# A change to a kernel

A Trainium2 kernel in raw Bass. Each change is traced through the code before it is run; then its result is given, and at the end why.

## The inputs

From the reference program:

~~~python
kernel_name = 'mk_gps_d1_gnn_r8_1a441d'
~~~

The reference program's inputs, by name, type and shape:

~~~text
x: float32 [6250, 256]
src: int32 [100000]
dst: int32 [100000]
L0_gnn_weight: float32 [256, 256]
L0_gnn_attn_l: float32 [4, 64]
L0_gnn_attn_r: float32 [4, 64]
L0_mix_w_qkv: float32 [1536, 256]
L0_mix_w_out: float32 [256, 512]
L0_mix_b_out: float32 [256]
L0_ffn_router_w1: float32 [256, 128]
L0_ffn_router_b1: float32 [128]
L0_ffn_router_w2: float32 [128, 6]
L0_ffn_router_b2: float32 [6]
L0_ffn_expert_w1: float32 [6, 256, 256]
L0_ffn_expert_b1: float32 [6, 256]
L0_ffn_expert_w2: float32 [6, 256, 256]
L0_ffn_expert_b2: float32 [6, 256]
L0_ffn_expert_w3: float32 [6, 256, 256]
L0_ffn_expert_b3: float32 [6, 256]
~~~

## The kernel

This version passes the check below. Parts that the changes do not touch are left out, as marked.

~~~python
import concourse.bass as bass
from concourse import mybir
from contextlib import ExitStack
FP32 = mybir.dt.float32
FP32R = mybir.dt.float32r
I32 = mybir.dt.int32
ALU = mybir.AluOpType
ACT = mybir.ActivationFunctionType
AX = mybir.AxisListType
N, D = 6250, 256
GH, GC = 4, 64
MH, MC = 8, 64
MI = MH * MC
E, F, RH = 6, 256, 128
EPS = 1e-5
P = 125
# ... lines 17 to 19 left out
KC = D // 128
AHEAD = 7
HALF = G // 2
Q = 10
GROUPS = T // Q
H = Q // 2
IN_G = 16 * 2 * H
# ... lines 27 to 53 stand in the diff
    with ctx:
        def sb(name, shape, dt=FP32):
            return ctx.enter_context(nc.sbuf_tensor(name, shape, dt))
        def sem(name):
            return ctx.enter_context(nc.semaphore(name))
        xt_tab = nc.dram_tensor("xt_tab", (N, XTW), FP32, kind="Internal").ap()
        al_tab = nc.dram_tensor("al_tab", (N, GH), FP32, kind="Internal").ap()
        tab0 = nc.dram_tensor("tab0", (E * REG + S, ROW), FP32, kind="Internal").ap()
        tab1 = nc.dram_tensor("tab1", (E * REG + S, ROW1), FP32, kind="Internal").ap()
        ident = sb("ident", [128, 128])
# ... lines 64 to 68 left out
        wkv_h, wkv_l = sb("wkv_h", [128, KC, 2 * MI], FP32R), sb("wkv_l", [128, KC, 2 * MI], FP32R)
        wg_h, wg_l = sb("wg_h", [128, KC, GW], FP32R), sb("wg_l", [128, KC, GW], FP32R)
        wq_sb = sb("wq_sb", [128, MI // 128, D])
        woT_sb = sb("woT_sb", [128, MI // 128, D])
        mix_w = sb("mix_w", [128, KC, D])
        rw1_sb = sb("rw1_sb", [128, KC, RH])
        rb1_sb = sb("rb1_sb", [RH, 1])
# ... lines 76 to 94 stand in the diff
        rs = sb("rs", [P, G])
        nmr = sb("nmr", [P, G])
        rs_all, nmr_all = sb("rs_all", [P, T + G]), sb("nmr_all", [P, T + G])
        work = sb("work", [128, 6 * MI])
        kv_raw = arena[:, 0:KC * 2 * MI].rearrange("p (c n) -> p c n", c=KC)
        g_at = KC * 2 * MI
# ... lines 101 to 125 left out
        idx_s, idx_d = sb("idx_s", [P, 2, H], I32), sb("idx_d", [P, 2, H], I32)
        lg = sb("lg", [P, 4, Q, EP])
        oh = sb("oh", [P, Q, 2, EP], FP32R)
        rk = sb("rk", [P, Q, 2, EP])
        tw = sb("tw", [P, 8, Q])
        posf = sb("posf", [P, Q, 2])
# ... lines 132 to 138 stand in the diff
        ntl = sb("ntl", [1, 2, EP])
        free = xring[:, :, :].rearrange("p g n -> p (g n)")
        ge_at = 2 * EP * NM
        gn_at = ge_at + 2 * NTT * E
        ncmp = free[0:1, 0:ge_at].rearrange("p (k e m) -> p k e m", k=2, e=EP)
        ends = sb("ends", [1, 2, EP])
        jj = sb("jj", [1, NTT])
        ge = free[0:1, ge_at:gn_at].rearrange("p (k j e) -> p k j e", k=2, j=NTT)
# ... lines 147 to 159 stand in the diff
        d_ps = ctx.enter_context(nc.psum_tensor("d_ps", [128, 512], FP32))
        def half_t(bank):
            return bank[:, 0:KC * 128].rearrange("p (c n) -> p c n", c=KC)
        ma_ps = [kv_ps[0][:, 0:512], kv_ps[0][:, 512:1024]]
# ... lines 164 to 171 stand in the diff
        centred, kvh_done = sem("centred"), sem("kvh_done")
        split_h, split_l = sem("split_h"), sem("split_l")
        bs_done, ag_done, sd_done, fin_done = sem("bs_done"), sem("ag_done"), sem("sd_done"), sem("fin_done")
        xn_ready, pt_ready, xh_ready, xl_ready = sem("xn_ready"), sem("pt_ready"), sem("xh_ready"), sem("xl_ready")
        k_ready, v_ready, xt_ready = sem("k_ready"), sem("v_ready"), sem("xt_ready")
        sqk_done, sqv_done, red_done, sse_done = sem("sqk_done"), sem("sqv_done"), sem("red_done"), sem("sse_done")
        pr_done, sr_done, rc_done = sem("pr_done"), sem("sr_done"), sem("rc_done")
        ks_ready, xts_done, dots_done = sem("ks_ready"), sem("xts_done"), sem("dots_done")
        xt_out = [sem(f"xt_out{h}") for h in range(2)]
        dT_done, a_done, as_done, m_done, mw_done = (sem("dT_done"), sem("a_done"), sem("as_done"),
                                                     sem("m_done"), sem("mw_done"))
        idx_done = sem("idx_done")
        g_in = [sem(f"g_in{b}") for b in range(2)]
        al_step, al_ready, ex_done = sem("al_step"), sem("al_ready"), sem("ex_done")
        xn1_done, t1_done, xT1_done, ma_done = sem("xn1_done"), sem("t1_done"), sem("xT1_done"), sem("ma_done")
        gp_done, gt_done, y2_done, x2_done = sem("gp_done"), sem("gt_done"), sem("y2_done"), sem("x2_done")
        bs2_done, ag2_done, sd2_done, fin2_done = sem("bs2_done"), sem("ag2_done"), sem("sd2_done"), sem("fin2_done")
        xn2_done, t2_done, xT2_done = sem("xn2_done"), sem("t2_done"), sem("xT2_done")
        rh_done, rhT_done, lg_done = sem("rh_done"), sem("rhT_done"), sem("lg_done")
        step_done, lgx_ready, ex2_done, d_ready, ex3_done = (sem("step_done"), sem("lgx_ready"), sem("ex2_done"),
                                                        sem("d_ready"), sem("ex3_done"))
        oh_ready, rk_done, row_ready = sem("oh_ready"), sem("rk_done"), sem("row_ready")
        sc_out = [sem(f"sc_out{g}") for g in range(Q)]
# ... lines 195 to 203 stand in the diff
        al_t = al_tab.rearrange("(p t) n -> p t n", t=T)
        W1, W2, RAW = 16 * 4, 16 * 12, 16 * 3
        def groups(engine, step):
            step(0, None, 0)
            with engine.Fori(0, GROUPS // 2) as it:
                step(it * 2 + 1, it * 2, 1)
                step(it * 2 + 2, it * 2 + 1, 0)
# ... lines 211 to 221 stand in the diff
            def chunks(w):
                return w.rearrange("(c p) n -> p c n", p=128)
            ev = [w.rearrange("e (c p) n -> e p c n", p=128) for w in (ew1, ew2, ew3)]
            def expert(at):
                for layer in range(3):
                    wide = weight_in[:, layer * LW:(layer + 1) * LW].rearrange("p (c n) -> p c n", c=KC)
                    sp.dma_start(wide, ev[layer][at, :, :, :].rearrange("a p c n -> (a p) c n")).then_inc(raw_in, 16)
            for g in range(G):
                if g == 2:
                    sp.dma_start(kv_raw, chunks(w_kv)).then_inc(w1_in, 16)
                    sp.dma_start(wg_raw[:, :, 0:D], chunks(w_g)).then_inc(w1_in, 16)
                    for s, a in enumerate((a_r, a_l)):
                        sp.dma_start(att_bc[:, s, :], a.rearrange("h c -> (h c)").partition_broadcast(128)).then_inc(w1_in, 16)
                sp.dma_start(xring[:, g, :], x_t[:, g, :]).then_inc(x_in[g], 16)
            expert(slice(0, 1))
            sp.dma_start(src_all[:, :], src[0:N].rearrange("(p t) -> p t", t=T)).then_inc(w2_in, 16)
            sp.dma_start(dst_all[:, :], dst[0:N].rearrange("(p t) -> p t", t=T)).then_inc(w2_in, 16)
            sp.dma_start(wq_sb[:, :, :], chunks(w_q)).then_inc(w2_in, 16)
            sp.dma_start(woT_sb[:, :, :], chunks(w_oT)).then_inc(w2_in, 16)
            sp.dma_start(bo_sb, b_out.partition_broadcast(33)).then_inc(w2_in, 16)
            sp.dma_start(rw1_sb[:, :, :], chunks(rw1)).then_inc(w2_in, 16)
# ... lines 243 to 251 stand in the diff
                    sp.dma_start(xring[:, g, :], x_t[:, at(g), :].rearrange("p a n -> p (a n)")).then_inc(x_in[g], 16)
                    if g == 3:
                        sp.wait_ge(split_l, it + 1)
# ... lines 255 to 258 left out
            def store(it, h):
                lo = HALF * h
                sp.wait_ge(xts_done, it * G + (1 + lo + HALF))
                sp.dma_start(xt_t[:, bass.ds(it * G + lo, HALF), :], xts[:, lo:lo + HALF, 0:XTW]).then_inc(xt_out[h], 16)
# ... lines 263 to 277 left out
            def fill_up(k):
                tab = (tab0, tab1)[k]
                rows = skip_rows[:, ROW1 - tab.shape[1]:ROW1]
                if k == 1:
                    sp.dma_start(tab[E * REG:E * REG + S, :], rows).then_inc(fill_out[k], 16)
                sp.load(end_regs, fill[0:1, k, 0:E])
                for reg in end_regs:
                    end = sp.snap(reg, min_val=0, max_val=(E - 1) * REG + N)
                    sp.dma_start(tab[bass.ds(end, S), :], rows).then_inc(fill_out[k], 16)
            fill_up(0)
            sp.wait_ge(tab_done, 1)
# ... lines 289 to 318 stand in the diff
                pool.memset(buf[:, :, :, :].bitcast(FP32), 0.0).then_inc(x_zero, 1)
            pool.memset(ident[:, :], 0.0).then_inc(pool_c, 1)
            pool.memset(tri[:, :].bitcast(FP32), 0.0).then_inc(pool_c, 1)
# ... lines 322 to 339 left out
            part = -(-S // Q)
            pool.wait_ge(pool_c, 12)
            for g in range(Q):
                lo, hi = g * part, min(g * part + part, S)
                pool.dma_start(tab0[E * REG + lo:E * REG + hi, :], skip_rows[lo:hi, D:ROW1]).then_inc(sc_out[g], 16)
            def wait_alone(semaphore, value):
                value = pool.to_reg(value)
                pool.wait_ge(pool_c, 1)
                pool.wait_ge(semaphore, value)
# ... lines 349 to 354 left out
            def gathers(n, b, at, turn):
# ... lines 356 to 362 left out
                for g in range(H):
                    pool.indirect_dma_start(out=alg[:, b, g, :], out_offset=None, in_=al_tab,
                                            in_offset=bass.IndirectOffsetOnAxis(ap=idx_s[:, b, g:g + 1], axis=0)
                                            ).then_inc(g_in[b], 16)
                    pool.indirect_dma_start(out=xtg[:, b, g, :], out_offset=None, in_=xt_tab,
                                            in_offset=bass.IndirectOffsetOnAxis(ap=idx_d[:, b, g:g + 1], axis=0)
# ... lines 369 to 376 left out
            pool.wait_ge(w2_in, W2)
            for b in range(2):
                gathers(b, b, slice(b * H, b * H + H), None)
            with pool.Fori(0, 2) as it:
                for b in range(2):
                    gathers(it * 2 + (2 + b), b, bass.ds(it * Q + (2 + b) * H, H), it)
            for n in range(GROUPS):
                scatters(n, n % 2)
                if n + 3 < GROUPS:
# ... lines 386 to 407 stand in the diff
            def stdev(h, value):
                lo = HALF * h
                act.wait_ge(ag_done, value)
                act.activation(sd[:, lo:lo + HALF], mv[:, lo:lo + HALF, 1], ACT.Sqrt, bias=eps_sb[0:P, 0:1]).then_inc(sd_done, 1)
            def upper(b):
                act.activation(x_h[:, b, :, 0:P], half_t(pt[b])[:, :, 0:P], ACT.Copy).then_inc(xh_ready, 1)
# ... lines 414 to 416 left out
            act.wait_ge(prep, PREP_EPS)
# ... lines 418 to 447 left out
            act.activation(a_sb, kv_ps[0][:, :].rearrange("p (b n) -> p b n", b=MI // 128), ACT.Copy,
                           scale=1.0 / N).then_inc(as_done, 1)
            act.wait_ge(m_done, 1)
            act.activation(mix_w[:, :, :], pt[0][:, :].rearrange("p (c n) -> p c n", c=KC), ACT.Copy).then_inc(mw_done, 1)
            def normal1(a, g):
# ... lines 453 to 456 left out
                act.activation(xn[:, g % 2, :], xring[:, j, :], ACT.Identity, bias=nmr_all[:, bass.ds(n, 1)],
                               scale=rs_all[:, bass.ds(n, 1)]).then_inc(xn1_done, 1)
# ... lines 459 to 465 left out
            def step(a, b, p):
                def softmax(h):
                    act.wait_ge(al_ready, a * 2 + (h + 1))
                    act.activation(al[:, 2, :, :], al[:, 1, :, :], ACT.Exp).then_inc(ex_done, 1)
                if b is not None:
                    act.wait_ge(ag2_done, b * Q + Q)
                    act.activation(sd[:, :], mv[:, :, 1], ACT.Sqrt, bias=eps_sb[0:P, 0:1]).then_inc(sd2_done, 1)
                if a is not None:
                    softmax(0)
                def normal2(g):
                    if g >= 2:
                        act.wait_ge(t2_done, b * Q + (g - 1))
                    act.activation(xnr[:, g % 2, :], xr[1 - p][:, g, 0:D], ACT.Identity,
                                   bias=xr[1 - p][:, g, C_NMR:C_NMR + 1],
                                   scale=xr[1 - p][:, g, C_R:C_R + 1]).then_inc(xn2_done, 1)
                def hidden(g):
                    act.wait_ge(rh_done, b * Q + (g + 1))
                    act.activation(rhT[:, g % 2, :], rh_ps[g % 2][:, 0:P], ACT.Relu, bias=rb1_sb[:, 0:1]).then_inc(rhT_done, 1)
                if b is not None:
                    act.wait_ge(fin2_done, b * 2 + 2)
                    normal2(0)
                for g in range(Q):
                    if a is not None:
                        upper1(a, g + 1)
                        normal1(a, g + 2)
                        if g == H - 1:
                            softmax(1)
                    if b is not None:
                        for q in B_TILES[g]:
                            if q + 1 < Q:
                                normal2(q + 1)
                            act.wait_ge(t2_done, b * Q + (q + 1))
                            act.activation(xTr[:, q % 2, :, 0:P], half_t(pt[1])[:, :, 0:P], ACT.Copy).then_inc(xT2_done, 1)
                            if q > 0:
                                hidden(q - 1)
                if b is not None:
                    hidden(Q - 1)
                    act.wait_ge(lgx_ready, b + 1)
                    act.activation(lg[:, 2, :, :], lg[:, 1, :, :], ACT.Exp).then_inc(ex2_done, 1)
# ... lines 505 to 542 stand in the diff
            def link(ins):
                done[0] += 1
                ins.then_inc(prep, 1)
                dve.wait_ge(prep, done[0])
# ... lines 547 to 549 left out
            def wait_alone(semaphore, value):
                value = dve.to_reg(value)
                dve.wait_ge(prep, 1)
                dve.wait_ge(semaphore, value)
# ... lines 554 to 556 left out
            def finish(h, n, at):
                lo = HALF * h
                part = slice(lo, lo + HALF)
# ... lines 560 to 566 left out
            def normal(j, b):
                dve.tensor_scalar(xn[:, b, :], xring[:, j, :], rs[:, j:j + 1], nmr[:, j:j + 1],
                                  ALU.mult, ALU.add).then_inc(xn_ready, 1)
# ... lines 570 to 582 left out
            for half in range(2):
# ... lines 584 to 588 left out
                for c in range(KC):
                    last = dve.tensor_tensor(kv_v[:, c, :, :], kv_v[:, c, :, :], mean_v[:, c, :].unsqueeze(2).to_broadcast([128, MH, MC]), ALU.add)
# ... lines 591 to 593 left out
            for s in range(2):
                link(dve.tensor_tensor(att_pr, wg_raw[:, :, 0:D], att_bc[:, s, :].unsqueeze(1).to_broadcast([128, KC, D]), ALU.mult))
                last = dve.reduce_sum(wg_raw[:, :, D + GH * s:D + GH * (s + 1)], att_pr.rearrange("p c (h n) -> p c h n", n=GC), axis=AX.X)
# ... lines 597 to 609 left out
            def prepare():
                dve.wait_ge(split_l, E)
                link(dve.memset(bo_hl[:, :].bitcast(FP32), 0.0))
                link(dve.memset(sel_hl[:, :].bitcast(FP32), 0.0))
                for q in (0, 32):
                    link(dve.memset(sel_hl[q:q + 1, :].bitcast(FP32), 1.0))
                dve.wait_ge(w2_in, W2)
# ... lines 617 to 622 stand in the diff
                dve.wait_ge(pool_c, 12)
                link(dve.tensor_copy(base[0:1, :, :], ebase[0:1, :, :]))
                assert done[0] == PREP_2, done[0]
            with dve.Fori(0, ITERS) as it:
# ... lines 627 to 666 left out
            def step(a, b, p):
                if b is not None:
                    row = xr[1 - p]
                    dve.wait_ge(sd2_done, b + 1)
                    dve.reciprocal(row[:, :, C_R], sd[:, :]).then_inc(fin2_done, 1)
                    dve.wait_ge(fin2_done, b * 2 + 1)
                    dve.scalar_tensor_tensor(row[:, :, C_NMR], mv[:, :, 0], -1.0, row[:, :, C_R], ALU.mult, ALU.mult).then_inc(fin2_done, 1)
                if a is not None:
                    sums(a, p)
                if b is not None:
                    route(b, 1 - p)
# ... lines 678 to 734 left out
            def route(b, p):
                row = xr[p]
                n = [0]
                def link(ins):
                    n[0] += 1
                    ins.then_inc(step_done, 1)
                    dve.wait_ge(step_done, b * R_STEPS + n[0])
# ... lines 742 to 796 left out
            for k in range(2):
# ... lines 798 to 800 left out
                tlink(dve.reduce_sum(tf[:, 1, k, :], gn[:, k, :, :], axis=AX.X))
                tlink(dve.tensor_tensor(tf[:, 2, k, :], jj[:, :], tf[:, 1, k, :], ALU.subtract))
                tlink(dve.tensor_scalar(tf[:, 3, k, :], ge[:, k, :, E - 1], -1.0, 1.0, ALU.mult, ALU.add))
                tlink(dve.tensor_tensor(tf[:, 4, k, :], tf[:, 2, k, :], tf[:, 3, k, :], ALU.mult))
                tlink(dve.tensor_scalar(tf[:, 5, k, :], tf[:, 4, k, :], float(S), None, ALU.mult))
# ... lines 806 to 842 stand in the diff
                for c in range(KC):
                    last = pe.transpose(half_t(bank)[:, c, 0:p], rows[:, c * 128:(c + 1) * 128], ident[0:p, 0:p])
                return last
            def product(outp, lane, w_h, w_l, xl, ready):
                for c in range(KC):
                    pe.matmul(outp, x_h[:, lane, c, :], w_h(c), start=c == 0, stop=False)
                    pe.matmul(outp, x_h[:, lane, c, :], w_l(c), start=False, stop=False)
                if ready is not None:
                    pe.wait_ge(xl, ready)
                for c in range(KC):
                    last = pe.matmul(outp, x_l[:, lane, c, :], w_h(c), start=False, stop=c == KC - 1)
                return last
# ... lines 855 to 860 left out
            def dots(b):
                for q in range(MI // 128):
                    at = slice(q * 128, (q + 1) * 128)
                    last = pe.matmul(d_ps[:, at], vs[:, b, at], ks[:, b, at], start=False, stop=False, skip_group_check=True)
# ... lines 865 to 885 left out
            for q in range(MI // 128):
                last = pe.matmul(kv_ps[0][:, q * D:(q + 1) * D], dotsT[:, q, :], woT_sb[:, q, :], start=True, stop=True)
# ... lines 888 to 890 left out
            for c in range(KC):
                for q in range(MI // 128):
                    last = pe.matmul(pt[0][:, c * D:(c + 1) * D], wq_sb[:, q, c * 128:(c + 1) * 128], a_sb[:, q, :],
# ... lines 894 to 903 left out
            def mix(a, g):
# ... lines 905 to 910 left out
                for c in range(KC):
                    last = pe.matmul(out_ps, xT[:, b, c, 0:P], mix_w[:, c, :], start=False, stop=c == KC - 1)
# ... lines 913 to 916 left out
            def step(a, b, p):
                def t2(g):
                    pe.wait_ge(xn2_done, b * Q + (g + 1))
                    if g > 0:
                        pe.wait_ge(xT2_done, b * Q + g)
                    transpose(pt[1], xnr[:, g % 2, :], P).then_inc(t2_done, 1)
                def hidden(g):
                    pe.wait_ge(xT2_done, b * Q + (g + 1))
                    for c in range(KC):
                        last = pe.matmul(rh_ps[g % 2][:, 0:P], rw1_sb[:, c, :], xTr[:, g % 2, c, 0:P], start=c == 0, stop=c == KC - 1)
                    last.then_inc(rh_done, 1)
                def logits(g):
                    pe.wait_ge(rhT_done, b * Q + (g + 1))
                    pe.matmul(lg_ps[:, g, :], rhT[:, g % 2, :], rw2_sb[:, :], start=False, stop=g == Q - 1,
                              skip_group_check=True).then_inc(lg_done, 1)
                if b is not None:
                    t2(0)
                    pe.matmul(lg_ps, ones[0:1, 0:P].bitcast(FP32), rb2_sb[0:1, :].unsqueeze(1).to_broadcast([1, Q, EP]), start=True, stop=False,
                              skip_group_check=True)
                for g in range(Q):
                    if a is not None:
                        mix(a, g + 1)
                        t1(a, g + 2)
                    if b is not None:
                        for q in B_TILES[g]:
                            if q + 1 < Q:
                                t2(q + 1)
                            hidden(q)
                            if q > 0:
                                logits(q - 1)
                if b is not None:
                    logits(Q - 1)
                    pe.wait_ge(oh_ready, b + 1)
                    pe.matmul(rk_ps, tri[:, :], oh[:, :, :, :], start=True, stop=False, skip_group_check=True)
                    pe.matmul(rk_ps, ones[:, :].bitcast(FP32), base[:, :, :].unsqueeze(1).to_broadcast([P, Q, 2, EP]), start=False, stop=False,
                              skip_group_check=True)
                    for g in range(Q - 1):
                        last = pe.matmul(rk_ps[:, g + 1:Q, :, :], ones[:, :],
                                         oh[:, g, :, :].unsqueeze(1).to_broadcast([P, Q - 1 - g, 2, EP]),
                                         start=False, stop=g == Q - 2, skip_group_check=True)
                    last.then_inc(rk_done, 1)
            groups(pe, step)
            pe.wait_ge(step_done, GROUPS * R_STEPS)
# ... lines 960 to 998 stand in the diff
    from concourse.bass_utils import run_bass_kernel_spmd as run
    wqkv = np.asarray(inputs["L0_mix_w_qkv"])
# ... lines 1001 to 1021 left out
~~~

## The check

Each version is built for the chip and then run in the instruction-level simulator with its race detector on. The run must end, and the outputs must be finite and agree with the reference within bounds. A version can fail by a data race, a semaphore race, a deadlock, NaN or inf, wrong values, a read of memory that it has not written, or a refusal by the build. The simulator fills memory that was never written with NaN and refuses most reads of bytes that still belong to an earlier tile.

## Change 1, to the kernel above

~~~diff
--- before.py
+++ after.py
@@ -27,27 +27,23 @@
 XTW = D + GH
 GW = D + 2 * GH
 S = 128
+HB = 2
 REG = N + S
 EP = 8
 NT = (N + E * (S - 1)) // S
-LEAD = 3
-U = 9
+PAIRS = NT // HB
+U = 7
+U1 = 5
+EL = 3
 ROW = D + 6
 C_NMR, C_R, C_W, C_TOK, C_POS = D, D + 1, D + 2, D + 4, D + 5
 ROW1 = D + ROW
 SKIP = 1 << 20
 LW = KC * F
 EW = 3 * LW
-ORDER = [("product", 1, 0), ("transpose", 0, 2), ("product", 1, 1), ("transpose", 1, 0),
-         ("product", 1, 2), ("transpose", 1, 1), ("product", 2, 0), ("transpose", 1, 2),
-         ("product", 2, 1), ("transpose", 2, 0), ("product", 2, 2), ("transpose", 2, 1),
-         ("product", 3, 0), ("transpose", 2, 2), ("product", 3, 1), ("transpose", 0, 0),
-         ("product", 3, 2), ("transpose", 0, 1)]
-NORMAL_AFTER = [(1, 0), (1, 2), (2, 1)]
-WEIGHT_AFTER = [(2, 2), (0, 0), (0, 1)]
 B_TILES = [(0, 1)] + [(g + 1,) for g in range(1, Q - 1)] + [()]
 AL_STEPS, R_STEPS = 6, 20
-PREP_EPS, PREP_W, PREP_2 = 1, 12, 23
+PREP_EPS, PREP_W, PREP_2 = 1, 12, 27
 def gps_layer(nc, x, src, dst, w_kv, w_q, w_oT, b_out, w_g, a_l, a_r, rw1, rb1, rw2, rb2,
               ew1, eb1, ew2, eb2, ew3, eb3, out):
     ctx = ExitStack()
@@ -76,19 +72,21 @@
         rw2_sb = sb("rw2_sb", [RH, EP])
         rb2_sb = sb("rb2_sb", [P, EP])
         we_h, we_l = sb("we_h", [128, E * EW], FP32R), sb("we_l", [128, E * EW], FP32R)
-        be_sb = sb("be_sb", [128, E * 3 * F])
+        be_sb = sb("be_sb", [128, E * 2 * F])
+        be_v = be_sb[:, :].rearrange("p (e l n) -> p e l n", e=E, l=2)
+        b3_hl = sb("b3_hl", [128, E * D], FP32R)
         bo_hl = sb("bo_hl", [128, D], FP32R)
-        sel_hl = sb("sel_hl", [128, S], FP32R)
+        sel_hl = sb("sel_hl", [128, 128], FP32R)
         src_all, dst_all = sb("src_all", [P, T], I32), sb("dst_all", [P, T], I32)
         weight_in = sb("weight_in", [128, Q * ROW])
         raw_e = weight_in[:, 0:EW]
         bo_sb = weight_in[0:33, EW:EW + D]
-        skip_rows = sb("skip_rows", [S, ROW1])
+        skip_rows = sb("skip_rows", [128, ROW1])
         eps_sb = sb("eps_sb", [128, 1])
-        arena = sb("arena", [128, U * ROW1])
+        arena = sb("arena", [128, U1 * HB * ROW1])
         xring = sb("xring", [P, G, D])
         xn = sb("xn", [P, 2, D])
-        x_h, x_l = sb("x_h", [128, 3, KC, 128], FP32R), sb("x_l", [128, 3, KC, 128], FP32R)
+        x_h, x_l = sb("x_h", [128, 2, KC, 128], FP32R), sb("x_l", [128, 2, KC, 128], FP32R)
         st = sb("st", [P, G, 6])
         mv = sb("mv", [P, G, 2])
         sd = sb("sd", [P, G])
@@ -132,7 +130,7 @@
         pos0 = sb("pos0", [P, 2, Q], I32)
         base = sb("base", [P, 2, EP])
         bsum = sb("bsum", [P, 2, EP])
-        NTT = NT + LEAD
+        NTT = NT
         NM = -(-N // S)
         cnt = sb("cnt", [1, 2, EP])
         nmul = sb("nmul", [1, NM])
@@ -147,13 +145,25 @@
         gn = free[0:1, gn_at:gn_at + 2 * NTT * E].rearrange("p (k j e) -> p k j e", k=2, j=NTT)
         tf = sb("tf", [1, 8, 2, NTT])
         tab_row = sb("tab_row", [1, 2, NTT], I32)
-        tab_e = sb("tab_e", [1, 2, NTT // 3, 4], I32)
+        tab_e = sb("tab_e", [1, 2, NTT], I32)
         fill = sb("fill", [1, 2, EP], I32)
-        rb = arena[:, :].rearrange("p (u n) -> p u n", u=U)
-        xe = sb("xe", [S, 3, D])
-        hs = sb("hs", [S, 3, D])
-        xnr = xe[0:P, :, :]
-        xTr = hs[:, :, :].rearrange("p b (c n) -> p b c n", c=KC)
+        rb = [(arena, weight_in)[u >= U1][:, at:at + HB * ROW1].rearrange("p (b n) -> p b n", b=HB)
+              for u in range(U) for at in (u % U1 * HB * ROW1,)]
+        WT = HB * KC * S
+        staged = sb("staged", [128, E * D])
+        xe = staged[:, 0:2 * HB * D].rearrange("p (a b n) -> p a b n", a=2, b=HB)
+        hs = staged[:, 2 * HB * D:2 * HB * D + 2 * D].rearrange("p (a c n) -> p a c n", a=2, c=KC)
+        b3_raw = staged[0:33, :]
+        def halves(rows, at):
+            return rows[:, at:at + WT].rearrange("p (b c n) -> p b c n", b=HB, c=KC)
+        def rows_of(rows, at):
+            return rows[:, at:at + HB * F].rearrange("p (b n) -> p b n", b=HB)
+        hs1, hs2 = rows_of(work, 0), rows_of(work, HB * F)
+        old_h, old_l = [w[:, :, :].rearrange("p c n -> p (c n)") for w in (wkv_h, wkv_l)]
+        in_h, h1_h, h2_h = [halves(old_h, WT * i) for i in range(3)]
+        in_l, h1_l, h2_l = [halves(old_l, WT * i) for i in range(3)]
+        xnr = xe[0:P, :, 0, :]
+        xTr = hs
         kv_ps = [ctx.enter_context(nc.psum_tensor(f"kv_ps{b}", [128, 2 * MI], FP32)) for b in range(2)]
         pt = [ctx.enter_context(nc.psum_tensor(f"pt{b}", [128, 512], FP32)) for b in range(2)]
         xt_ps = ctx.enter_context(nc.psum_tensor("xt_ps", [128, 512], FP32))
@@ -164,8 +174,13 @@
         rh_ps = [kv_ps[1][:, 0:512], kv_ps[1][:, 512:1024]]
         lg_ps = xt_ps[0:P, 0:Q * EP].rearrange("p (g e) -> p g e", g=Q)
         rk_ps = d_ps[0:P, 0:Q * 2 * EP].rearrange("p (g k e) -> p g k e", g=Q, k=2)
-        t_ps = [pt[0], pt[1], xt_ps]
-        l_ps = [kv_ps[0][:, 0:512], kv_ps[0][:, 512:1024], kv_ps[1][:, 0:512]]
+        def quad(bank):
+            return bank[:, 0:WT].rearrange("p (b c n) -> p b c n", b=HB, c=KC)
+        def two_rows(bank):
+            return bank[:, 0:HB * F].rearrange("p (b n) -> p b n", b=HB)
+        tin_ps, th1_ps, th2_ps = quad(pt[0]), quad(pt[1]), quad(xt_ps)
+        l1_ps, l2_ps = two_rows(kv_ps[0][:, 0:512]), two_rows(kv_ps[0][:, 512:1024])
+        l3_ps = [two_rows(kv_ps[1][:, 512 * b:512 * b + 512]) for b in range(2)]
         x_in = [sem(f"x_in{g}") for g in range(G)]
         w1_in, w2_in, raw_in = sem("w1_in"), sem("w2_in"), sem("raw_in")
         pool_c, prep, x_zero = sem("pool_c"), sem("prep"), sem("x_zero")
@@ -195,9 +210,12 @@
         cnt_done, tstep, tab_done, fill_out = sem("cnt_done"), sem("tstep"), sem("tab_done"), [sem(f"fill_out{k}") for k in range(2)]
         fill_ready = sem("fill_ready")
         r_in = [sem(f"r_in{u}") for u in range(U)]
-        xe_done, et_done, eh_done, el_done = sem("xe_done"), sem("et_done"), sem("eh_done"), sem("el_done")
-        l_done, hs_done = sem("l_done"), sem("hs_done")
-        o_done, w_done, z_done = sem("o_done"), sem("w_done"), sem("z_done")
+        xe_done, tin_done, in_h_done, in_l_done = sem("xe_done"), sem("tin_done"), sem("in_h_done"), sem("in_l_done")
+        l1_done, hs1_done, th1_done = sem("l1_done"), sem("hs1_done"), sem("th1_done")
+        h1_h_done, h1_l_done = sem("h1_h_done"), sem("h1_l_done")
+        l2_done, hs2_done, th2_done = sem("l2_done"), sem("hs2_done"), sem("th2_done")
+        h2_h_done, h2_l_done = sem("h2_h_done"), sem("h2_l_done")
+        l3_done, y_done = sem("l3_done"), sem("y_done")
         z_out = [sem(f"z_out{u}") for u in range(U)]
         x_t = x.rearrange("(p t) n -> p t n", t=T)
         xt_t = xt_tab.rearrange("(p t) n -> p t n", t=T)
@@ -211,11 +229,25 @@
             step(None, GROUPS - 1, 1)
         def first(n, count=1):
             return isinstance(n, int) and n < count
-        def experts(engine, regs, k, at):
-            engine.load(regs, tab_e[0:1, k, bass.ds(at, 1), 0:3].rearrange("p a l -> p (a l)"))
-            return [engine.snap(reg, min_val=0, max_val=E - 1) for reg in regs]
-        def output(k, u):
-            return rb[:, u, 0:D] if k == 0 else rb[:, u, D:2 * D]
+        def experts(engine, regs, k, j):
+            part = regs[(j // EL) % 2]
+            engine.load(part, tab_e[0:1, k, j * HB:(j + EL) * HB])
+            return [engine.snap(reg, min_val=0, max_val=E - 1) for reg in part]
+        def expert_regs(engine, name):
+            return [[engine.alloc_register(f"{name}{h}_{i}") for i in range(EL * HB)] for h in range(2)]
+        def tiles(engine, k, regs, step):
+            es = {}
+            for j in range(-1, PAIRS + 2):
+                if has(j) and j % EL == 0:
+                    for i, e in enumerate(experts(engine, regs, k, j)):
+                        es[j + i // HB, i % HB] = e
+                step(j, es)
+        def turn(n):
+            return n // U
+        def uses(u, n):
+            return (n - u + U - 1) // U
+        def has(j):
+            return 0 <= j < PAIRS
         block = ctx.enter_context(nc.Block())
         @block.sync
         def _(sp):
@@ -243,9 +275,9 @@
             sp.dma_start(rb1_sb[:, :], rb1.rearrange("(p a) -> p a", a=1)).then_inc(w2_in, 16)
             sp.dma_start(rw2_sb[:, 0:E], rw2).then_inc(w2_in, 16)
             sp.dma_start(rb2_sb[:, 0:E], rb2.partition_broadcast(P)).then_inc(w2_in, 16)
-            be_v = be_sb[:, :].rearrange("p (e l n) -> p e l n", e=E, l=3)
-            for layer, b in enumerate((eb1, eb2, eb3)):
+            for layer, b in enumerate((eb1, eb2)):
                 sp.dma_start(be_v[:, :, layer, :], b.partition_broadcast(128)).then_inc(w2_in, 16)
+            sp.dma_start(b3_raw, eb3.rearrange("e n -> (e n)").partition_broadcast(33)).then_inc(w2_in, 16)
             def reload(it, at, expert_at):
                 for g in range(G):
                     sp.wait_ge(xn_ready, it * G + (g + 1))
@@ -289,30 +321,26 @@
             sp.wait_ge(fill_out[0], 16 * E)
             for g in range(Q):
                 sp.wait_ge(sc_out[g], 16 * (GROUPS + 1))
-            def load(k, u, at, turn=None):
+            def load(k, j):
                 tab = (tab0, tab1)[k]
-                first = sp.value_load(tab_row[0:1, k, at], min_val=0, max_val=E * REG)
-                if turn is not None:
-                    sp.wait_ge(z_out[u], turn * 16 + 16 * (k * (NT // U) + 1))
-                sp.dma_start(rb[:, u, ROW1 - tab.shape[1]:ROW1], tab[bass.ds(first, S), :]).then_inc(r_in[u], 16)
+                n = k * PAIRS + j
+                for h in range(HB):
+                    first = sp.value_load(tab_row[0:1, k, j * HB + h:j * HB + h + 1], min_val=0, max_val=E * REG)
+                    if h == 0 and turn(n) > 0:
+                        sp.wait_ge(z_out[n % U], turn(n) * 16 * HB)
+                    sp.dma_start(rb[n % U][:, h, ROW1 - tab.shape[1]:ROW1], tab[bass.ds(first, S), :]).then_inc(r_in[n % U], 16)
             for k in range(2):
                 if k == 1:
                     sp.wait_ge(tab_done, 2)
                     for u in range(U):
-                        sp.wait_ge(z_out[u], 16 * (NT // U))
-                    sp.wait_ge(xe_done, NT + LEAD)
+                        sp.wait_ge(z_out[u], 16 * HB * uses(u, PAIRS))
                     sp.wait_ge(fill_out[1], 16 * (E + 1))
-                for u in range(U):
-                    load(k, u, slice(u, u + 1))
-                if k == 0:
-                    fill_up(1)
-                with sp.Fori(0, NT // U - 1) as it:
-                    for u in range(U):
-                        load(k, u, bass.ds(it * U + (U + u), 1), it)
-                for u in range(LEAD):
-                    load(k, u, slice(NT + u, NT + u + 1), NT // U - 1)
+                for j in range(PAIRS):
+                    load(k, j)
+                    if k == 0 and j == U - 1:
+                        fill_up(1)
             for u in range(U):
-                sp.wait_ge(z_out[u], 16 * 2 * (NT // U))
+                sp.wait_ge(z_out[u], 16 * HB * uses(u, 2 * PAIRS))
         @block.gpsimd
         def _(pool):
             for buf in (x_h, x_l):
@@ -386,22 +414,21 @@
                     for b in range(2):
                         gathers(n * 2 + (6 + b), b, slice(n * Q + (6 + b) * H, n * Q + (7 + b) * H), n + 2)
             for k in range(2):
-                with pool.Fori(0, NT // U) as it:
-                    for u in range(U):
-                        wait_alone(w_done, it * U + (k * NT + u + 1))
-                        pool.tensor_tensor(rb[:, u, 0:D], rb[:, u, 0:D], rb[:, u, D:2 * D], ALU.add).then_inc(z_done, 1)
-                        wait_alone(z_done, it * U + (k * NT + u + 1))
+                for j in range(PAIRS):
+                    u = (k * PAIRS + j) % U
+                    for h in range(HB):
+                        pool.wait_ge(y_done, (k * PAIRS + j) * HB + h + 1)
                         if k == 0:
                             pool.indirect_dma_start(
                                 out=tab1, out_offset=bass.IndirectOffsetOnAxis(
-                                    ap=rb[:, u, D + C_POS:D + C_POS + 1].bitcast(I32), axis=0),
-                                in_=rb[:, u, :], in_offset=None, bounds_check=E * REG - 1, oob_is_err=False
+                                    ap=rb[u][:, h, D + C_POS:D + C_POS + 1].bitcast(I32), axis=0),
+                                in_=rb[u][:, h, :], in_offset=None, bounds_check=E * REG - 1, oob_is_err=False
                             ).then_inc(z_out[u], 16)
                         else:
                             pool.indirect_dma_start(
                                 out=out, out_offset=bass.IndirectOffsetOnAxis(
-                                    ap=rb[:, u, D + C_TOK:D + C_TOK + 1].bitcast(I32), axis=0),
-                                in_=rb[:, u, 0:D], in_offset=None, bounds_check=N - 1, oob_is_err=False
+                                    ap=rb[u][:, h, D + C_TOK:D + C_TOK + 1].bitcast(I32), axis=0),
+                                in_=rb[u][:, h, 0:D], in_offset=None, bounds_check=N - 1, oob_is_err=False
                             ).then_inc(z_out[u], 16)
         @block.scalar
         def _(act):
@@ -505,38 +532,31 @@
                     act.wait_ge(d_ready, b + 1)
                     act.activation(tw[:, 5, :], tw[:, 4, :], ACT.Exp).then_inc(ex3_done, 1)
             groups(act, step)
-            def normal(k, j, it):
-                u, turn = j % U, j // U
-                loads = NT // U + (1 if u < LEAD else 0)
-                act.wait_ge(r_in[u], it * 16 + 16 * (k * loads + turn + 1))
-                act.activation(xe[:, j % 3, :], rb[:, u, D:2 * D], ACT.Identity,
-                               bias=rb[:, u, D + C_NMR:D + C_NMR + 1],
-                               scale=rb[:, u, D + C_R:D + C_R + 1]).then_inc(xe_done, 1)
-            def upper3(layer, lane, n):
-                act.wait_ge(et_done, n)
-                act.activation(x_h[:, lane, :, :], half_t(t_ps[lane]), ACT.Relu if layer else ACT.Copy).then_inc(eh_done, 1)
             for k in range(2):
-                nt = k * (NT * 3 + 2)
-                for j in range(LEAD):
-                    normal(k, j, 0)
-                for j in range(2):
-                    upper3(0, j, nt + j + 1)
-                with act.Fori(0, NT // U) as it:
-                    n, j = 2, LEAD
-                    for group in range(U // 3):
-                        for kind, layer, lane in ORDER:
-                            if kind == "product":
-                                continue
-                            n += 1
-                            upper3(layer, lane, it * (3 * U) + (nt + n))
-                            if (layer, lane) in NORMAL_AFTER:
-                                normal(k, j, it)
-                                j += 1
-                            if (layer, lane) in WEIGHT_AFTER:
-                                u = group * 3 + WEIGHT_AFTER.index((layer, lane))
-                                act.wait_ge(o_done, it * U + (k * NT + u + 1))
-                                act.activation(output(k, u), output(k, u), ACT.Copy,
-                                               scale=rb[:, u, D + C_W + k:D + C_W + k + 1]).then_inc(w_done, 1)
+                def normal(j):
+                    n = k * PAIRS + j
+                    act.wait_ge(r_in[n % U], 16 * HB * (turn(n) + 1))
+                    for h in range(HB):
+                        row = rb[n % U][:, h, :]
+                        act.activation(xe[:, j % 2, h, :], row[:, D:2 * D], ACT.Identity,
+                                       bias=row[:, D + C_NMR:D + C_NMR + 1],
+                                       scale=row[:, D + C_R:D + C_R + 1]).then_inc(xe_done, 1)
+                def step(j):
+                    done = k * PAIRS + j + 1
+                    if has(j + 1):
+                        act.wait_ge(tin_done, done + 1)
+                        act.activation(in_h, tin_ps, ACT.Copy).then_inc(in_h_done, 1)
+                    if has(j + 2):
+                        normal(j + 2)
+                    if has(j):
+                        act.wait_ge(th1_done, done)
+                        act.activation(h1_h, th1_ps, ACT.Relu).then_inc(h1_h_done, 1)
+                    if has(j - 1):
+                        act.wait_ge(th2_done, done - 1)
+                        act.activation(h2_h, th2_ps, ACT.Relu).then_inc(h2_h_done, 1)
+                normal(0)
+                for j in range(-1, PAIRS + 1):
+                    step(j)
         @block.vector
         def _(dve):
             done = [0]
@@ -617,6 +637,11 @@
                 link(dve.tensor_copy(bo_hl[0:1, :], bo_sb[0:1, :]))
                 link(dve.tensor_copy(bo_hl[32:33, :], bo_sb[32:33, :]))
                 link(dve.tensor_tensor(bo_hl[32:33, :], bo_sb[32:33, :], bo_hl[32:33, :].bitcast(FP32), ALU.subtract))
+                link(dve.memset(b3_hl[:, :].bitcast(FP32), 0.0))
+                b3 = b3_raw
+                link(dve.tensor_copy(b3_hl[0:1, :], b3[0:1, :]))
+                link(dve.tensor_copy(b3_hl[32:33, :], b3[32:33, :]))
+                link(dve.tensor_tensor(b3_hl[32:33, :], b3[32:33, :], b3_hl[32:33, :].bitcast(FP32), ALU.subtract))
                 link(dve.memset(rw2_sb[:, E:EP], 0.0))
                 link(dve.memset(rb2_sb[:, E:EP], -1e30))
                 link(dve.memset(base[:, :, :], 0.0))
@@ -806,37 +831,42 @@
                 tlink(dve.scalar_tensor_tensor(tf[:, 6, k, :], tf[:, 0, k, :], float(REG), tf[:, 5, k, :], ALU.mult, ALU.add))
                 tlink(dve.tensor_scalar(tf[:, 7, k, :], tf[:, 0, k, :], float(E - 1), None, ALU.min))
                 tlink(dve.tensor_copy(tab_row[:, k, :], tf[:, 6, k, :]))
-                dve.tensor_copy(tab_e[:, k, :, 0:3], tf[:, 7, k, :].rearrange("p (j l) -> p j l", l=3)).then_inc(tab_done, 1)
+                dve.tensor_copy(tab_e[:, k, :], tf[:, 7, k, :]).then_inc(tab_done, 1)
             dve.wait_ge(tab_done, 2)
-            e_regs = [dve.alloc_register(f"dve_e{i}") for i in range(3)]
-            def lower3(layer, lane, n):
-                dve.wait_ge(eh_done, n)
-                hi = x_h[:, lane, :, :].bitcast(FP32)
-                if layer:
-                    ins = dve.scalar_tensor_tensor(x_l[:, lane, :, :], half_t(t_ps[lane]), 0.0, hi, ALU.max, ALU.subtract)
-                else:
-                    ins = dve.tensor_tensor(x_l[:, lane, :, :], half_t(t_ps[lane]), hi, ALU.subtract)
-                ins.then_inc(el_done, 1)
+            dve_e = expert_regs(dve, "dve_e")
             for k in range(2):
-                nt, nl = k * (NT * 3 + 2), k * NT * 3
-                for j in range(2):
-                    lower3(0, j, nt + j + 1)
-                with dve.Fori(0, NT // U) as it:
-                    n, m, j, i = 2, 0, 0, 0
-                    for group in range(U // 3):
-                        es = experts(dve, e_regs, k, it * (U // 3) + group)
-                        for kind, layer, lane in ORDER:
-                            if kind == "transpose":
-                                n += 1
-                                lower3(layer, lane, it * (3 * U) + (nt + n))
-                                continue
-                            m += 1
-                            u = group * 3 + lane
-                            dve.wait_ge(l_done, it * (3 * U) + (nl + m))
-                            at = es[lane] * (3 * F) + (layer - 1) * F
-                            rows = output(k, u) if layer == 3 else hs[:, lane, :]
-                            dve.tensor_tensor(rows, l_ps[lane][:, 0:F], be_sb[:, bass.ds(at, F)],
-                                              ALU.add).then_inc(o_done if layer == 3 else hs_done, 1)
+                def plus_bias(rows, outp, layer, j, es, finished):
+                    for h in range(HB):
+                        at = es[j, h] * (2 * F) + layer * F
+                        dve.tensor_tensor(rows[:, h, :], outp[:, h, :], be_sb[:, bass.ds(at, F)], ALU.add).then_inc(finished, 1)
+                def plus_rows(j):
+                    n = k * PAIRS + j
+                    for h in range(HB):
+                        row, w = rb[n % U][:, h, :], D + C_W + k
+                        dve.wait_ge(l3_done, n * HB + h + 1)
+                        dve.scalar_tensor_tensor(row[:, 0:D], l3_ps[n % 2][:, h, :], row[:, w:w + 1],
+                                                 row[:, D:2 * D] if k == 0 else row[:, 0:D],
+                                                 ALU.mult, ALU.add).then_inc(y_done, 1)
+                def step(j, es):
+                    done = k * PAIRS + j + 1
+                    if has(j):
+                        dve.wait_ge(l1_done, done)
+                        plus_bias(hs1, l1_ps, 0, j, es, hs1_done)
+                    if has(j + 1):
+                        dve.wait_ge(in_h_done, done + 1)
+                        dve.tensor_tensor(in_l, tin_ps, in_h.bitcast(FP32), ALU.subtract).then_inc(in_l_done, 1)
+                    if has(j - 1):
+                        dve.wait_ge(l2_done, done - 1)
+                        plus_bias(hs2, l2_ps, 1, j - 1, es, hs2_done)
+                    if has(j):
+                        dve.wait_ge(h1_h_done, done)
+                        dve.scalar_tensor_tensor(h1_l, th1_ps, 0.0, h1_h.bitcast(FP32), ALU.max, ALU.subtract).then_inc(h1_l_done, 1)
+                    if has(j - 2):
+                        plus_rows(j - 2)
+                    if has(j - 1):
+                        dve.wait_ge(h2_h_done, done - 1)
+                        dve.scalar_tensor_tensor(h2_l, th2_ps, 0.0, h2_h.bitcast(FP32), ALU.max, ALU.subtract).then_inc(h2_l_done, 1)
+                tiles(dve, k, dve_e, step)
         @block.tensor
         def _(pe):
             def transpose(bank, rows, p):
@@ -960,39 +990,52 @@
             pe.matmul(d_ps[0:P, 0:2 * EP], ones[:, :].bitcast(FP32), base[:, :, :].rearrange("p k e -> p (k e)"), start=True, stop=True).then_inc(cnt_done, 1)
             pe.wait_ge(split_l, E)
             pe.wait_ge(tab_done, 2)
-            e_regs = [pe.alloc_register(f"pe_e{i}") for i in range(3)]
+            pe_e = expert_regs(pe, "pe_e")
+            def turned(outp, rows):
+                for h in range(HB):
+                    for c in range(KC):
+                        last = pe.transpose(outp[:, h, c, :], rows[:, h, c * 128:(c + 1) * 128], ident[:, :])
+                return last
+            def expert_layer(outp, layer, hi, lo, e):
+                at = e * EW + layer * LW
+                if layer == 2:
+                    pe.matmul(outp, sel_hl[:, :], b3_hl[:, bass.ds(e * D, D)], start=True, stop=False)
+                for c in range(KC):
+                    w = bass.ds(at + c * F, F)
+                    pe.matmul(outp, hi[:, c, :], we_h[:, w], start=c == 0 and layer < 2, stop=False)
+                    pe.matmul(outp, hi[:, c, :], we_l[:, w], start=False, stop=False)
+                    last = pe.matmul(outp, lo[:, c, :], we_h[:, w], start=False, stop=c == KC - 1)
+                return last
             for k in range(2):
-                nt, nx, nh = k * (NT * 3 + 2), k * (NT + LEAD), k * NT * 2
-                if k == 1:
-                    pe.wait_ge(el_done, nt)
-                for j in range(2):
-                    pe.wait_ge(xe_done, nx + j + 1)
-                    transpose(t_ps[j], xe[:, j, :], S).then_inc(et_done, 1)
-                with pe.Fori(0, NT // U) as it:
-                    x_n, h_n, m = 2, 0, 0
-                    for group in range(U // 3):
-                        es = experts(pe, e_regs, k, it * (U // 3) + group)
-                        for kind, layer, lane in ORDER:
-                            if kind == "transpose":
-                                if layer == 0:
-                                    x_n += 1
-                                    pe.wait_ge(xe_done, it * U + (nx + x_n))
-                                    rows = xe[:, lane, :]
-                                else:
-                                    h_n += 1
-                                    pe.wait_ge(hs_done, it * (2 * U) + (nh + h_n))
-                                    rows = hs[:, lane, :]
-                                transpose(t_ps[lane], rows, S).then_inc(et_done, 1)
-                                continue
-                            m += 1
-                            e = es[lane]
-                            ready = it * (3 * U) + (nt + m)
-                            pe.wait_ge(eh_done, ready)
-                            at = e * EW + (layer - 1) * LW
-                            product(l_ps[lane][:, 0:F], lane,
-                                    lambda c, at=at: we_h[:, bass.ds(at + c * F, F)],
-                                    lambda c, at=at: we_l[:, bass.ds(at + c * F, F)],
-                                    el_done, ready).then_inc(l_done, 1)
+                def step(j, es):
+                    done = k * PAIRS + j + 1
+                    if has(j):
+                        pe.wait_ge(in_l_done, done)
+                        for h in range(HB):
+                            last = expert_layer(l1_ps[:, h, :], 0, in_h[:, h, :, :], in_l[:, h, :, :], es[j, h])
+                        last.then_inc(l1_done, 1)
+                    if has(j + 1):
+                        pe.wait_ge(xe_done, (done + 1) * HB)
+                        turned(tin_ps, xe[:, (j + 1) % 2, :, :]).then_inc(tin_done, 1)
+                    if has(j - 1):
+                        pe.wait_ge(h1_l_done, done - 1)
+                        for h in range(HB):
+                            last = expert_layer(l2_ps[:, h, :], 1, h1_h[:, h, :, :], h1_l[:, h, :, :], es[j - 1, h])
+                        last.then_inc(l2_done, 1)
+                    if has(j):
+                        pe.wait_ge(hs1_done, done * HB)
+                        turned(th1_ps, hs1).then_inc(th1_done, 1)
+                    if has(j - 2):
+                        n = done - 3
+                        pe.wait_ge(h2_l_done, n + 1)
+                        if n >= 2:
+                            pe.wait_ge(y_done, (n - 1) * HB)
+                        for h in range(HB):
+                            expert_layer(l3_ps[n % 2][:, h, :], 2, h2_h[:, h, :, :], h2_l[:, h, :, :], es[j - 2, h]).then_inc(l3_done, 1)
+                    if has(j - 1):
+                        pe.wait_ge(hs2_done, (done - 1) * HB)
+                        turned(th2_ps, hs2).then_inc(th2_done, 1)
+                tiles(pe, k, pe_e, step)
 def kernel(**inputs):
     import numpy as np
     import concourse.bacc as bacc
~~~

### Trace

1. The hunks in order.
 - Constants: HB=2, PAIRS, U=7, U1=5, EL=3; ORDER and LEAD go; PREP_2 goes from 23 to 27.
 - Buffers: be_sb holds two layers, b3_hl is new, arena is U1\*HB\*ROW1, x_h and x_l have two lanes.
 - Tables: NTT=NT, tab_e becomes [1,2,NTT].
 - Views: rb over arena and weight_in; xe, hs and b3_raw over `staged`; hs1/hs2 over work; in/h1/h2 halves over wkv_h and wkv_l.
 - PSUM: tin on pt[0], th1 on pt[1], th2 on xt_ps, l1/l2 on the banks of kv_ps[0], l3 on the banks of kv_ps[1].
 - Semaphores: one set per stage, with y_done replacing o/w/z_done.
 - Helpers: expert_regs, tiles, turn, uses, has.
 - SP: eb3 goes to b3_raw; loads are unrolled.
 - Pool: scatters only, no add.
 - ACT, DVE and PE: unrolled stage pipelines. DVE prepare gains four links.

2. Sizes. NT = (6250+762)//128 = 54, PAIRS = 27, and 27 is a multiple of EL=3. ROW1 = 518, so a slot is 1036 floats. Arena holds 5 slots in 5180. Slots 5 and 6 lie in weight_in at 0 and 1036, ending at 2072 of 2620. `staged` has 1536 floats: xe 0..1024, hs 1024..1536. The halves end at 1536 of wkv's 2048. hs2 ends at 1024 of work's 3072. Arena grows 2072 bytes per partition, x_h and x_l give back 2048, be_sb against b3_hl cancels, and xe plus hs against staged cancels. The small tables shrink. Space closes.

3. Prepare. The four new links are memset, copy, copy and subtract: 23+4 = 27, so the assertion holds. w2_in still gets 12 DMAs: nine plus two biases plus b3_raw, equal to W2 = 16\*12. Could xnr overwrite b3_raw too early? normal2 waits fin2_done, which DVE raises in `step` after prepare, whose link waits finish each read. That closes. sel_hl rows 0 and 32 are ones, and b3_hl rows 0 and 32 hold the high and low parts, so the layer-2 opening matmul adds b3. be_sb index e\*2F + layer\*F fits for layers 0 and 1.

4. Ring. Pair n uses slot n%7. For n=7, turn=1 and SP waits z_out[0] ≥ 32, both scatters of pair 0. uses(u,27): u=0 gives 4 (0,7,14,21), u=5 gives 4 (5,12,19,26), u=6 gives 3. At k=1, n=27 has slot 6, turn 3: wait 96, which pairs 6,13,20 supply. r_in waits 32\*(turn+1), and the next load of a slot follows z_out, so no later DMA can fill that count. The removed `sp.wait_ge(xe_done, NT + LEAD)` served extra loads that no longer exist; ACT's row reads precede y_done through xe, the stages and l3.
 First use: `sp.wait_ge(sc_out[g], 16 * (GROUPS + 1))` covers scatters from the earlier row buffers.

5. Registers. At j=0 half 0 is loaded, at j=3 half 1, at j=6 half 0 again. Step 6 uses es[4], es[5] and es[6]; the first two are in half 1. The last block, j=24, reads tab_e 48..54, which is NTT. At k=1, j=0 reloads half 0 after step 28 has been issued. This closes.

6. Input stage. PE in step j waits `in_l_done` ≥ done, runs l1(j), then turns tin(j+1). Both readers of tin_ps(j) are then finished. ACT writes in_h(j+1) after tin_done(j+1), which follows l1(j) on PE; the Trainium skill's TensorE page says matmuls complete in program order. ACT's normal(j+2) rewrites xe[j%2] after tin_done(j+1), later than tin(j). At k=1, step -1 waits xe_done 56, supplied by 54 plus two. Closed.

7. Middle stages, j=5. th1_ps is rewritten after h1_l_done for pair 4. l2_ps is rewritten after hs2_done from step 4. hs1 is rewritten after l1_done(5), which follows th1(4). th2_ps(4) follows `pe.wait_ge(h2_l_done, n + 1)` with n=3. All close. l1_done and l2_done are raised only on the second half's last matmul, so DVE never reads those banks while PE writes them.

8. Deadlock question. PE step 0 needs in_l 1, which DVE step -1 gives after ACT step -1. th1(0) needs hs1_done 2 from DVE step 0. l3(0) in PE step 2 needs h2_l 1 from DVE step 1. DVE's plus_rows(0) in step 2 comes after h1_l(2), whose th1(2) PE issues before l3(0). ACT runs to 27 and DVE/PE to 28, so the last pair drains: h2_h(26) in ACT step 27, l3(26) in PE step 28. No cycle.

9. Output stage. PE:
 `expert_layer(l3_ps[n % 2][:, h, :], 2, ...).then_inc(l3_done, 1)` for each h.
 DVE: `dve.wait_ge(l3_done, n * HB + h + 1)`, then it reads `l3_ps[n % 2][:, h, :]`.
 two_rows puts h=0 in columns 0..255 and h=1 in columns 256..511 of one 2 KiB bank. For n=0, l3_done=1 appears when half 0 ends. DVE's wait for 1 opens and it reads columns 0..255 of kv_ps[1]'s first bank over all 128 partitions. PE goes straight on with seven matmuls into columns 256..511 of that bank. Is there a wait between them? The only PE wait here is `pe.wait_ge(y_done, (n - 1) * HB)`, placed before both halves, about pair n-2. Nothing orders DVE's read of half 0 against PE's write of half 1.
 The bytes are disjoint and the h=1 start clears only written bits, so values by bytes are right. The Trainium skill's PSUM page, however, says a TensorE write and a VectorE read in the same bank and quadrant collide even at disjoint columns, and asks for a guard by bank.

10. Could DVE be late enough? In step 2 its preceding work is h1_l(2), gated by th1(2), which PE issues ahead of l3(0). DVE can therefore be already waiting at l3_done when half 0 ends. The pattern recurs for all 54 pairs, so an overlap is likely somewhere.

11. Remaining places. plus_rows reads PSUM once, plus a row and a [128,1] weight from SBUF, which is legal. At k=0 it adds row D:2D and at k=1 row 0:D, loaded from tab1. Pool waits y_done per half, so each scatter reads finished rows. These close.

12. Ranking. Stage order, counts, sizes and values hold. The single fault is the unordered DVE read and PE write in one l3 bank, first at n=0. Its effect depends on the check working by bank rather than by bytes. The forecast is a PSUM bank conflict.

Verdict before the run: it fails with a data race (chance of passing: 38 in 100).

### Result

The version failed with a data race.

~~~text
PsumBankConflict: PSUM bank conflict (core 0): DVE READ(kv_ps1) and the earlier PE WRITE(kv_ps1) both use PSUM bank 2, partitions 0-31, and nothing orders them: the earlier instruction is PE instruction #1893 and engine DVE is only synchronized with PE instructions through #1886.
Prior Instruction I-9596 :  PE Matmult out=[dt.float32@kv_ps1_set+256:[[1024, 128], [1, 256]]] in=[dt.float32r@we_h_set:R[PE_tmp_9590][[9216, 128], [1, 256]], dt.float32r@wkv_l_set+1408:[[2048, 128], [1, 128]]] start_tensor_calc=False stop_tensor_calc=True tile_size=(128, 128) tile_position=(0, 0)  update:S[l3_done]++1
Current Instruction I-5941 : DVE TensorScalarPtr wait:S[l3_done]>=1 out=[dt.float32@arena_set:[[5180, 128], [1, 256]]] in=[dt.float32@kv_ps1_set:[[1024, 128], [1, 256]], dt.float32@arena_set+514:[[5180, 128], [1, 1]], dt.float32@arena_set+256:[[5180, 128], [1, 256]]] op0=AluOpType.mult reverse0=False op1=AluOpType.add reverse1=False apply_transpose=False is_tensor_scalar_addr=False is_scalar_tensor_tensor=True is_tensor_tensor_scan=False negate_second_output=False  update:S[y_done]++1
~~~

## Trying a fix

Step 9 found this: the DVE read waiting for `l3_done` >= 1 is pair 0, half 0; PE #1893, writing `kv_ps1_set+256`, is half 1's seventh matmul, beyond #1886. The wait must count both halves; raising its value alone does that.

~~~diff
--- before.py
+++ after.py
@@ -844,5 +844,5 @@
                     for h in range(HB):
                         row, w = rb[n % U][:, h, :], D + C_W + k
-                        dve.wait_ge(l3_done, n * HB + h + 1)
+                        dve.wait_ge(l3_done, (n + 1) * HB)
                         dve.scalar_tensor_tensor(row[:, 0:D], l3_ps[n % 2][:, h, :], row[:, w:w + 1],
                                                  row[:, D:2 * D] if k == 0 else row[:, 0:D],
~~~

PE still raises `l3_done` twice a pair, so (n + 1) * HB opens after half 1's last matmul. Reuse of the bank by pair n + 2 stays behind `y_done`, and the other bank serves pair n + 1. No increment or buffer changes, and the second half needs nothing from `plus_rows` of its own pair, so no deadlock arises. The remaining risk is a later fault in the scatters or in buffers whose earlier uses are left out. Chance of passing: 88 in 100.

The patched version passed the check.

The run showed no second fault behind this one in the simulator, though the patched version was not run on a chip. The patch cures the fault: both halves finish before either read. It gives up the overlap of half 0's read with half 1's matmuls, and the `h` = 1 wait now repeats the first. "The wait must count both halves" is too strong: PE could wait for half 0's `y_done` before half 1. No other printed place needs mending.

## Why change 1 failed

The Trainium skill's PSUM page decides the case: accesses by different engines to one bank and quadrant must be ordered even when their columns are disjoint. By that page, a real overlap raises `PSUM_COLLISION` and mostly spoils the reader's data. On a chip. Not run.

Before the change, each lane of `l_ps` had a bank to itself, and `l_done` was raised only after the whole `product` in it.

The trace in hindsight. The forecast was right and reached by the true cause; step 9 decided it. One statement there is false: it calls the `y_done` wait the only PE wait, but `pe.wait_ge(h2_l_done, n + 1)` also stands before both halves, and for n=0 the `y_done` wait is not issued. Neither orders the read against half 1. The result settles the doubt left in step 12: the checker works by bank and objects even though the columns are disjoint. The question of timing in step 10 did not matter to it, since the message names the missing order. The patched version keeps the ring, register, stage-order and count logic of steps 4 to 8 unchanged, so its pass supports those closings in the simulator. Two closings rested on lines left out: step 3 on where `prepare` is called, and step 4 on the earlier scatters behind `sc_out`.

To carry over. When two halves of a product share one PSUM bank and quadrant and a semaphore is raised after each half, check whether the reader of the first half can run beside the matmuls of the second; disjoint columns do not protect it.
